# Opening schedule: filling the key-side rows of ones, reordering the QK weight heads, and batch-0 normalisation timing

A Trainium2 kernel in raw Bass, reviewed for correctness before it was run.

## The reference

~~~python
import numpy as np
import jax
import jax.numpy as jnp
def _softmax(x, axis=-1):
    return jax.nn.softmax(x, axis=axis)
def _gelu(x):
    return jax.nn.gelu(x, approximate=True)
def _silu(x):
    return jax.nn.silu(x)
def _sigmoid(x):
    return jax.nn.sigmoid(x)
def _layernorm(x, axis=-1, eps=1e-05):
    m = jnp.mean(x, axis=axis, keepdims=True)
    v = jnp.var(x, axis=axis, keepdims=True)
    return (x - m) / jnp.sqrt(v + eps)
def _scatter_add(tgt, idx, src, axis=0):
    return tgt.at[idx].add(src)
def _segment_sum(src, seg, n):
    return jax.ops.segment_sum(src, seg, n)
kernel_name = 'mk_macaron_d1_jaxref_r4_edfe48'
def setup_inputs(seed: int=0):
    np.random.seed(seed)
    _w = jnp.asarray
    def _L0_attn_setup():
        import jax, jax.numpy as jnp
        import numpy as np
        B, T, D = (2, 512, 256)
        H = 16
        HD = D // H
        WINDOW = 128
        N_GLOBAL = 1
        SCALE = 1.0 / np.sqrt(HD)
        def _attend_mask(T):
            idx = jnp.arange(T)
            dist = jnp.abs(idx[:, None] - idx[None, :])
            attend = dist <= WINDOW
            glb = idx < N_GLOBAL
            attend = attend | glb[:, None] | glb[None, :]
            return attend
        key = jax.random.key(seed)
        ks = jax.random.split(key, 5)
        scale_w = 1.0 / np.sqrt(D)
        return {'x': jax.random.normal(ks[0], (B, T, D), dtype=jnp.float32), 'Wq': jax.random.normal(ks[1], (D, D), dtype=jnp.float32) * scale_w, 'Wk': jax.random.normal(ks[2], (D, D), dtype=jnp.float32) * scale_w, 'Wv': jax.random.normal(ks[3], (D, D), dtype=jnp.float32) * scale_w, 'Wo': jax.random.normal(ks[4], (D, D), dtype=jnp.float32) * scale_w}
    _L0_attn_in = _L0_attn_setup()
    def _L0_ffn_setup():
        import jax, jax.numpy as jnp
        import numpy as np
        CAPACITY_FACTOR = 1.25
        key = jax.random.key(seed)
        ks = jax.random.split(key, 6)
        B, S, H, E = (4, 1024, 256, 8)
        scale = 1.0 / np.sqrt(H)
        return {'tokens': jax.random.normal(ks[0], (B, S, H), dtype=jnp.float32), 'gate_w': jax.random.normal(ks[1], (E, H), dtype=jnp.float32) * scale, 'w1': jax.random.normal(ks[2], (E, H, H), dtype=jnp.float32) * scale, 'b1': jax.random.normal(ks[3], (E, H), dtype=jnp.float32) * 0.01, 'w2': jax.random.normal(ks[4], (E, H, H), dtype=jnp.float32) * scale, 'b2': jax.random.normal(ks[5], (E, H), dtype=jnp.float32) * 0.01}
    _L0_ffn_in = _L0_ffn_setup()
    _d = {'L0_attn_x': _L0_attn_in['x'], 'L0_attn_Wq': _L0_attn_in['Wq'], 'L0_attn_Wk': _L0_attn_in['Wk'], 'L0_attn_Wv': _L0_attn_in['Wv'], 'L0_attn_Wo': _L0_attn_in['Wo'], 'L0_ffn_gate_w': _L0_ffn_in['gate_w'], 'L0_ffn_w1': _L0_ffn_in['w1'], 'L0_ffn_b1': _L0_ffn_in['b1'], 'L0_ffn_w2': _L0_ffn_in['w2'], 'L0_ffn_b2': _L0_ffn_in['b2']}
    _x0 = _d['L0_attn_x']
    _d['L0_attn_x'] = jax.random.normal(jax.random.fold_in(jax.random.key(seed), 1), (4, 2048, 256), dtype=_x0.dtype)
    del _x0
    return _d
def reference(L0_attn_x, L0_attn_Wq, L0_attn_Wk, L0_attn_Wv, L0_attn_Wo, L0_ffn_gate_w, L0_ffn_w1, L0_ffn_b1, L0_ffn_w2, L0_ffn_b2):
    def _L0_attn_ref(x, Wq, Wk, Wv, Wo):
        import jax, jax.numpy as jnp
        import numpy as np
        B, T, D = (2, 512, 256)
        H = 16
        HD = D // H
        WINDOW = 128
        N_GLOBAL = 1
        SCALE = 1.0 / np.sqrt(HD)
        def _attend_mask(T):
            idx = jnp.arange(T)
            dist = jnp.abs(idx[:, None] - idx[None, :])
            attend = dist <= WINDOW
            glb = idx < N_GLOBAL
            attend = attend | glb[:, None] | glb[None, :]
            return attend
        Bb, Tt, Dd = x.shape
        q = (x @ Wq.T).reshape(Bb, Tt, H, HD).transpose(0, 2, 1, 3)
        k = (x @ Wk.T).reshape(Bb, Tt, H, HD).transpose(0, 2, 1, 3)
        v = (x @ Wv.T).reshape(Bb, Tt, H, HD).transpose(0, 2, 1, 3)
        attend = _attend_mask(Tt)
        logits = jnp.einsum('bhqd,bhkd->bhqk', q, k) * SCALE
        logits = jnp.where(attend[None, None, :, :], logits, -jnp.inf)
        weights = jax.nn.softmax(logits, axis=-1)
        weights = jnp.nan_to_num(weights)
        out = jnp.einsum('bhqk,bhkd->bhqd', weights, v)
        out = out.transpose(0, 2, 1, 3).reshape(Bb, Tt, Dd)
        return out @ Wo.T
    def _L0_ffn_ref(tokens, gate_w, w1, b1, w2, b2):
        import jax, jax.numpy as jnp
        import numpy as np
        CAPACITY_FACTOR = 1.25
        B, S, H = tokens.shape
        E = gate_w.shape[0]
        N = B * S
        cap = int(CAPACITY_FACTOR * N / E)
        x = tokens.reshape(N, H)
        probs = jax.nn.softmax(x @ gate_w.T, axis=-1)
        top2_w, top2_idx = jax.lax.top_k(probs, 2)
        a_e = top2_idx.reshape(-1)
        a_w = top2_w.reshape(-1)
        tok_id = jnp.arange(2 * N) // 2
        counts = jnp.bincount(a_e, length=E)
        keep = counts <= cap
        valid = keep[a_e]
        onehot = jax.nn.one_hot(a_e, E, dtype=jnp.int32)
        pos = jnp.take_along_axis(jnp.cumsum(onehot, axis=0) - 1, a_e[:, None], axis=1)[:, 0]
        p = jnp.where(valid, jnp.minimum(pos, cap - 1), cap)
        x_a = x[tok_id]
        buf = jnp.zeros((E, cap + 1, H), dtype=x.dtype).at[a_e, p].set(x_a)
        h = jax.nn.silu(jnp.einsum('ech,efh->ecf', buf, w1) + b1[:, None, :])
        y = jnp.einsum('ecf,egf->ecg', h, w2) + b2[:, None, :]
        contrib = y[a_e, p] * (a_w * valid.astype(x.dtype))[:, None]
        out = contrib.reshape(N, 2, H).sum(axis=1)
        return out.reshape(B, S, H)
    x = L0_attn_x
    x = x + 0.5 * _L0_ffn_ref(_layernorm(x, axis=-1), L0_ffn_gate_w, L0_ffn_w1, L0_ffn_b1, L0_ffn_w2, L0_ffn_b2)
    x = x + _L0_attn_ref(_layernorm(x, axis=-1), L0_attn_Wq, L0_attn_Wk, L0_attn_Wv, L0_attn_Wo)
    x = x + 0.5 * _L0_ffn_ref(_layernorm(x, axis=-1), L0_ffn_gate_w, L0_ffn_w1, L0_ffn_b1, L0_ffn_w2, L0_ffn_b2)
    return x
_drawn_inputs = setup_inputs
def setup_inputs(seed=0):
    import zlib
    import numpy as np
    out = dict(_drawn_inputs(seed))
    spreads = {}
    factors = {}
    for name, (base, spread) in spreads.items():
        noise = np.random.default_rng([zlib.crc32(name.encode()), seed]).standard_normal(out[name].shape)
        drawn = base * np.exp(spread * noise) if base else spread * noise
        out[name] = jnp.asarray(drawn.astype(out[name].dtype))
    for name, factor in factors.items():
        out[name] = (out[name] * factor).astype(out[name].dtype)
    return out
~~~

## The kernel before

This version passed the check below.

Parts that the change does not touch are left out, as marked.

~~~python
import concourse.bass as bass
from concourse import mybir
from contextlib import ExitStack
FP32 = mybir.dt.float32
BF16 = mybir.dt.bfloat16
I32 = mybir.dt.int32
ALU = mybir.AluOpType
ACT = mybir.ActivationFunctionType
AX = mybir.AxisListType
B, T, D = 4, 2048, 256
H, HD = 16, 16
E = 8
N = B * T
CAPACITY = int(1.25 * N / E)
EPS = 1e-5
LOGIT_SCALE = 0.25
WINDOW = 128
P = 128
NT = T // P
KC = D // P
HG = 4
NG = H // HG
SP = 32
VW = HD + 1
WIN = 2 * WINDOW + SP
TERMS = 6
KROWS = HD * TERMS
SROWS = KROWS + 3
MASKED = -1.0e30
C_IDENT = 0
C_BAND = C_IDENT + P
C_PICK = C_BAND + 3 * WIN
C_DIAG = C_PICK + NG * SP
C_RANK = C_DIAG + H * VW
C_LOWEST = C_RANK + E
C_END = C_LOWEST + 1
def build(nc, x, wqk, wback, wv, wo, gate, w1, b1, w2, b2, consts, x1, out):
    ctx = ExitStack()
    with ctx:
        def sb(name, shape, dt=FP32):
            return ctx.enter_context(nc.sbuf_tensor(name, shape, dt))
# ... lines 42 to 56 left out
        pieces = [sb(f"pieces{i}", [P, 3, 512], BF16) for i in range(2)]
        rest = sb("rest", [P, 512])
        wqk_sb = sb("wqk_sb", [P, NG, KC, P])
        wback_sb = sb("wback_sb", [P, NG, D])
        wv_sb = sb("wv_sb", [P, KC, D + HD])
        wo_sb = sb("wo_sb", [P, KC, D + E])
        gate_sb = sb("gate_sb", [P, KC, E])
        con = sb("con", [P, C_END])
        ones = sb("ones", [P, P])
        neg_half = sb("neg_half", [P, 4])
        v0_all = sb("v0_all", [P, H * VW])
        o_raw = sb("o_raw", [P, 4 * P])
        glob_term = sb("glob_term", [P, 4, HG, VW])
        recip = sb("recip", [P, 4, HG])
        s0T = sb("s0T", [P, NT, H])
        row_max = sb("row_max", [P, 2, HG, NT])
        p0_arg = sb("p0_arg", [P, NT, HG])
        p0 = sb("p0", [P, 2, NT, HG])
        neg_max = [sb(f"neg_max{i}", [NT * HG, P], BF16) for i in range(3)]
# ... lines 76 to 85 left out
        first_scaled = sb("first_scaled", [P, NG, SP])
        o0_norm = sb("o0_norm", [1, H, HD])
        flags_of = [sb(f"flags{i}", [1, E + 1], I32) for i in range(2)]
        any_kept = sb("any_kept", [1, 1], I32)
# ... lines 90 to 92 left out
        probs_flat = probs[:, :, :, :].rearrange("p a h n -> p (a h n)")
        wqk_raw = probs_flat[:, 0:NG * KC * P]
        arena = wback_sb[:, :, :].rearrange("p g d -> p (g d)")
        sg_arg = arena[:, 0:NT * H].rearrange("p (m h) -> p m h", h=H)
# ... lines 97 to 103 left out
        band = [con[:, C_BAND + i * WIN:C_BAND + (i + 1) * WIN] for i in range(3)]
        pick = con[:, C_PICK:C_PICK + NG * SP].rearrange("p (g c) -> p g c", g=NG)
        diag = con[:, C_DIAG:C_DIAG + H * VW]
        rank = con[:, C_RANK:C_RANK + E]
        v_heads = v_sb[:, :, :].rearrange("p t (h c) -> p t h c", c=VW)
        v_gates = v_sb[:, :, H * VW:H * VW + E]
        banks = [ctx.enter_context(nc.psum_tensor(f"bank{i}", [P, 512], FP32)) for i in range(8)]
        a_ring, b_ring, o_bank, misc = banks[0:3], banks[3:5], banks[5], banks[6:8]
        names = ["setup_in", "ident_in", "wqk_in", "pick_in", "ones_ready", "wo_in", "half_ready", "x_first0", "x_first1", "x_first2", "x_first3", "x_ring0", "x_ring1", "x_ring2",
                 "wqk_ready", "pads_ready", "k_ones", "v_pads", "wback_in",
                 "stats_ready", "moments_ready", "eps_added", "rstd_ready", "shift_ready", "xn_ready",
                 "base_ready", "logits_in", "move_ready", "moved", "fold_ready",
                 "misc_full0", "misc_full1", "misc_free0", "misc_free1",
                 "peak_ready", "peak0_ready", "sg_ready", "pg_ready", "pg_pads",
                 "row_copied", "row_recip", "row_ready", "first_row", "s0_ready",
                 "piece1_ready", "piece2_ready", "piece3_ready", "rest_ready", "stack0", "stack1", "stack2", "stack3",
                 "a_full", "a_free", "key0_ready", "max_piece", "max_rest", "max_stacked", "p0_diff",
                 "p0_arg_ready", "p0_ready", "b_full", "exp_ready", "band_ready", "pv_done", "o_copied",
                 "glob_ready", "o_added", "recip_ready", "stored", "stored0", "stored1", "stored2",
                 "route_step", "route_exp", "counted", "compared", "found",
                 "pe_step", "dve_step", "act_step", "pool_step"]
        sems = {n: ctx.enter_context(nc.semaphore(n)) for n in names}
        nums = [s.num for s in sems.values()]
        assert max(nums) - min(nums) + 1 == len(nums)
        S = sems
        def reset():
            nc.all_engine_barrier(sems_to_clear=range(min(nums), max(nums) + 1))
        def route(logits, flags):
            L = B * NT
# ... lines 133 to 293 left out
        LAG_B, LAG_PV = NT + 4, NT + 7
        LAG_TURN = LAG_PV + 4
        STACK_DMAS = 2 * TERMS
        MAX_STACKED = 16 * 3
        WARM = 36
        BUSY_XT = ((0, 4), (0, 5), (0, 8), (0, 3))
        BUSY_QK = (3, 4, 0, 0)
        BUSY_A = ((0, 0, 0, 1),)
        Q_TERMS = (0, 0, 1, 1, 0, 2)
        K_TERMS = (0, 1, 1, 0, 2, 0)
# ... lines 304 to 306 left out
        def pv_count(n, part):
            g, i = divmod(n, NT)
            return g * (3 * NT - 2) + min(3 * i + part, 3 * NT - 2)
        def window(j):
            return (P if j == 0 else 0), (2 * P if j == NT - 1 else 3 * P)
        QK_AT = (-43, -28, -10, 5, 25, 43, 52, 68, 83, 102, 117, 133, 149, 165, 178, 198)
        QK_APART = (2, 2, 2, 2, 2, 2, 1, 3, 1, 1, 1, 1, 1, 1, 2, 2)
        STACK_LAG = 22
        FILLING = 7
        LEFT_AT = {'COPY': 0, 'REST': 1, 'PIECE2': 4, 'PIECE3': 5}
        VALUES_AT = (36, 47, 56, 61, 70, 80, 88, 93)
        VALUES_APART = (2, 1, 1, 2, 2, 1, 1, 0)
        VALUES_AT_OPENING = (36, 47, 56, 61, 71, 80, 88, 94)
        VALUES_APART_OPENING = (1, 1, 1, 2, 2, 1, 1, 0)
        LOGITS_LAG = -2
        FIRST_AT = (-18, -3, 15, 33, 54, 63, 96, 111, 130)
        FIRST_AT_OPENING = (17, 22, 32, 44, 54, 55, 102, 112, 133)
        FIRST_APART = (1, 2, 1, 0, 0, 0, 0, 1, 0)
        EARLY_AT = (-79, -64, -49, -31)
        EARLY = {'LOAD': -20, 'MOMENTS': (1, 3, 5, 7), 'RSTD': 7, 'NORM': (12, 14, 16, 18), 'XT': 19}
        EARLY_AT_OPENING = (-62, -55, -42, -33)
        NORM_LATER = 3
        XT_AT_OPENING = (-40, -31, -24, 6)
        QK_AT_OPENING = (-38, -30, 1, 14, 25, 39, 52, 68, 84, 101, 123, 133, 153, 161, 178, 198)
        OPENING = {'ORDER_HEADS': -55, 'WBACK': -52, 'FOLD': 174, 'K_ONES': 45,
                   'FILL': 20, 'QK_APART': 1, 'STACK': 4, 'STACKS': 12}
        LATE_AT = (99, 115, 131, 146)
        LATE_AT_END = (51, 66, 83, 100)
        LATE = {'LOAD': -6, 'TURN_ATTN': 1, 'PROJECT': ((7, 8, 10, 10), (12, 12, 14, 14)),
                'BASE': 0, 'MOMENTS': (12, 17, 19, 21), 'RSTD': 23, 'STORE': 19}
        OUT_AT = (0, 0, 3, 3, 0, -1, -1, 0, 2, -1, 1, 0, 0, 0, 3, 4)
        OUT = {'TURN': 0, 'ADD': 0, 'RECIP': 1, 'MULT': 1}
        MAX_AT = {'KEY0': -1, 'TURN_MAX': 1, 'MAX': 2, 'PIECES': 3, 'P0': -1, 'EXP0': 6}
        def stages(nb, first):
            opens, begins, ends = {}, {}, {}
            def opening(quarter, *event):
                opens.setdefault(quarter, []).append(event)
            def begin(quarter, *event):
                begins.setdefault(quarter, []).append(event)
            def end(quarter, *event):
                ends.setdefault(quarter, []).append(event)
            BATCH, GROUP = 4 * NT * NG, 4 * NT
# ... lines 349 to 356 left out
            for i, (phase, b, c, at) in enumerate(order):
                plan = EARLY if phase == "EARLY" else LATE
                end(at + plan["LOAD"] if b or phase == "LATE" else -96, "LOAD", i)
                if phase == "LATE":
                    for p in range(2):
                        begin(at + LATE["TURN_ATTN"], "TURN_ATTN", i, p)
                        opening(at + LATE["TURN_ATTN"] + 1, "TURN_ATTN_IN", i, p)
                        for part, quarter in enumerate(LATE["PROJECT"][p]):
                            t, k = divmod(part, KC)
                            begin(at + quarter, "PROJECT", i, 2 * p + t, k)
                            if k == KC - 1:
                                opening(at + quarter + 1, "PROJECT_IN", i, 2 * p + t)
                    end(at + LATE["BASE"], "BASE", i)
                    end(at + LATE["STORE"], "STORE", i)
                for t in range(4):
                    quarter = plan["MOMENTS"][t]
                    if (phase, b, c) == ("LATE", nb - 1, 3):
                        quarter = LATE["PROJECT"][t // 2][KC * (t % 2) + KC - 1] + 1
                    end(at + quarter, "MOMENTS", i, t)
                end(at + plan["RSTD"], "RSTD", i)
                if phase == "EARLY":
                    for t in range(4):
                        opening(at + EARLY["NORM"][t] + (0 if b else NORM_LATER), "NORM", i, t)
                    turn = at + EARLY["XT"] if b else XT_AT_OPENING[c]
                    for p in range(2):
                        begin(turn, "XT", i, p)
                        opening(turn + 1, "XT_IN", i, p)
            for n in range(NG * nb):
                b, g = divmod(n, NG)
                for c in range(4):
                    at, apart = BATCH * b + QK_AT[4 * g + c], QK_APART[4 * g + c]
                    if b == 0:
                        at = QK_AT_OPENING[4 * g + c]
                        apart = apart if n else OPENING["QK_APART"]
                    for part in range(4):
                        begin(at + apart * part, "QK", n, c, part)
                    done = at + 3 * apart + 1
                    opening(done, "PIECE1", n, c)
                    if first and 2 <= 4 * n + c < FILLING:
                        opening(done + LEFT_AT["COPY"], "QK_COPY", n, c)
                        end(done + LEFT_AT["REST"], "REST_LEFT", n, c)
                        opening(done + LEFT_AT["PIECE2"], "PIECE2", n, c)
                        end(done + LEFT_AT["PIECE3"], "PIECE3", n, c)
                    else:
                        end(done, "REST", n, c)
# ... lines 402 to 418 left out
            for b in range(nb):
                for u in range(NT // 2):
                    at, apart = (BATCH * b + VALUES_AT[u], VALUES_APART[u]) if b else \
                        (VALUES_AT_OPENING[u], VALUES_APART_OPENING[u])
                    for part in range(4):
                        t, k = divmod(part, KC)
                        quarter = at + (apart * part if apart else t)
                        begin(quarter, "VALUES", b, 2 * u + t, k)
                        if k == KC - 1:
                            opening(quarter + 1, "VALUES_IN", b, 2 * u + t)
                    if u % 2:
                        end(quarter + LOGITS_LAG, "LOGITS", b, u // 2)
                end(BATCH * b - 40 if b else OPENING["WBACK"], "WBACK", b)
                for stage, at in enumerate(FIRST_AT if b else FIRST_AT_OPENING):
                    at += BATCH * b
                    for part in range(FIRST_PARTS[stage]):
                        begin(at + int(FIRST_APART[stage] * part), "FIRST", b, stage, part)
                    at += int(FIRST_APART[stage] * (FIRST_PARTS[stage] - 1)) + 1
                    opening(at, "FIRST_OUT" if stage == 2 else "FIRST_IN", b, stage)
                    if stage == 2:
                        end(at, "FIRST_IN", b, stage)
            end(OPENING["FILL"], "FILL")
            if first:
                end(OPENING["ORDER_HEADS"], "ORDER_HEADS")
                for i in range(2 * HG):
                    end(OPENING["K_ONES"] + 8 * i, "K_ONES", *divmod(i, HG))
                for half in range(2):
                    begin(OPENING["FOLD"] + 16 * half, "FOLD", half)
                    opening(OPENING["FOLD"] + 16 * half + 1, "FOLD_IN", half)
                at = BATCH * nb + 7
                for op in range(ROUTE_OPS):
                    end(at + 4 * op, "ROUTE", op)
                end(max(at + 4 * ROUTE_OPS, BATCH * nb + 4 * LAG_B) + 4, "COUNT")
            return order, opens, begins, ends
        ROUTE_OPS = 19
        ROUTED = B * NT + (B - 1) * NT
        FIRST_PARTS = (4, 4, 4, 1, 1, 1, 1, 4, 1)
        FILLS = ("XT", "TURN_ATTN", "PROJECT", "QK", "TURN_MAX", "TURN", "VALUES", "FIRST", "FOLD")
        PARTED = ("PROJECT", "QK", "VALUES", "FIRST")
        EMPTIED = {"XT_IN": "XT", "TURN_ATTN_IN": "TURN_ATTN", "PROJECT_IN": "PROJECT", "REST": "QK", "QK_COPY": "QK", "PIECES": "TURN_MAX",
# ... lines 459 to 500 left out
        def attend(nb, dram, batch_at, tiles_at, first):
# ... lines 502 to 563 left out
            with nc.Block() as block:
                @block.sync
                def _(sp):
                    if first:
                        sp.dma_start(x_tiles(0), rows(dram, 0)).then_inc(S["x_first0"], 16)
                        sp.dma_start(ident, consts[:, C_IDENT:C_IDENT + P]).then_inc(S["ident_in"], 16)
                        sp.dma_start(wqk_raw, wqk.rearrange("p g k n -> p (g k n)")).then_inc(S["wqk_in"], 16)
                        sp.dma_start(x_tiles(1), rows(dram, 1)).then_inc(S["x_first1"], 16)
                        for dst, src in (
# ... lines 573 to 583 left out
                    for kind, *n in events:
# ... lines 585 to 598 left out
                        elif kind == "WBACK":
# ... lines 600 to 602 left out
                            for half in range(2):
                                sp.dma_start(wback_sb[64 * half:64 * (half + 1), :, :].rearrange("p g d -> p (g d)"),
                                             wback[64 * half:64 * (half + 1), :, :]
                                             .rearrange("(h d) g n -> d h (g n)", h=HG)).then_inc(S["wback_in"], 16)
                        elif kind == "STACK":
                            g, c = n
# ... lines 609 to 611 left out
                            cols = slice(512 * c, 512 * (c + 1))
                            k_cols = slice(WINDOW + 512 * c, WINDOW + 512 * (c + 1))
                            for piece, ready in enumerate(("piece1_ready", "piece2_ready", "piece3_ready")):
                                sp.wait_ge(S[ready], i + 1)
                                for t in range(TERMS):
                                    at = slice(HD * t, HD * (t + 1))
                                    if Q_TERMS[t] == piece:
                                        sp.dma_start(q_stack[g % 2][at, :, cols], pieces[i % 2][0:64, piece, :])\
                                          .then_inc(stack_sem(i), 16)
                                    if K_TERMS[t] == piece and not (first and g == 0 and t):
                                        sp.dma_start(k_stack[g % 2][at, :, k_cols], pieces[i % 2][64:128, piece, :])\
                                          .then_inc(stack_sem(i), 16)
                        elif kind == "MAX":
                            g, = n
                            sp.wait_ge(*emptied("TURN_MAX", g))
                            for i in range(3):
                                sp.dma_start(q_stack[g % 2][KROWS + i:KROWS + i + 1, :, :], neg_max[i][:, :])\
                                  .then_inc(S["max_stacked"], 16)
                        elif kind == "STORE":
                            i, = n
                            for t in range(4):
                                sp.wait_ge(*emptied("PROJECT", i, t))
                            sp.dma_start(rows(out, i), x_tiles(i)).then_inc(store_of[i][0], 16)
                    for m in range(3):
                        laps = [lap for s, lap in store_of.values() if s is S[f"stored{m}"]]
                        if laps:
                            sp.wait_ge(S[f"stored{m}"], max(laps))
                @block.tensor
                def _(pe):
                    def keep_busy(count):
                        for _ in range(count):
                            pe.matmul(o_bank[:, 0:P], ones[:, :], ones[:, :], start=True, stop=True)
                    if first:
                        pe.wait_ge(S["ones_ready"], 1)
                        keep_busy(WARM)
                        pe.wait_ge(S["ident_in"], 16)
                    for kind, *n in events:
# ... lines 649 to 708 left out
                        elif kind == "QK":
                            g, c, part = n
                            half, k = divmod(part, KC)
                            if part == 0:
                                if g == 0 and first:
                                    keep_busy(BUSY_QK[c])
                                if g == 0 and c == 0 and first:
                                    pe.wait_ge(S["wqk_ready"], 1)
                                pe.wait_ge(*emptied("XT", early_index[g // NG, c], 1))
                                claim(pe, "QK", g, c)
# ... lines 719 to 740 left out
                        elif kind == "FIRST":
# ... lines 742 to 753 left out
                            elif stage == 1:
                                if part == 0:
                                    pe.wait_ge(*emptied("FIRST", b, 0))
                                    pe.wait_ge(S["wback_in"], 32 * (b + 1))
                                    claim(pe, "FIRST", b, stage)
                                k, half = divmod(part, 2)
# ... lines 760 to 791 left out
                            elif stage == 6:
                                pe.wait_ge(*emptied("VALUES", b, 0))
                                pe.wait_ge(S["v_pads"], 1)
                                claim(pe, "FIRST", b, stage)
                                last = pe.matmul(m[:, 0:H * VW], ones[0:1, :], v_sb[0:1, 0, 0:H * VW],
# ... lines 797 to 814 left out
                        elif kind == "A":
# ... lines 816 to 819 left out
                            if first and n == 0 and h == 0:
                                pe.wait_ge(S["pads_ready"], 1)
                            if h == 0 and t in (0, 3, 7, 11):
                                i = 4 * g + (t + 1) // 4
# ... lines 824 to 827 left out
                            for s in range(4):
                                q = P * t + SP * s
                                last = pe.matmul(a_ring[i % len(a_ring)][SP * s:SP * (s + 1), 0:WIN],
                                                 q_stack[g % 2][0:KROWS, h, q:q + SP],
                                                 k_stack[g % 2][0:KROWS, h, q:q + WIN],
                                                 start=True, stop=True)
                            last.then_inc(S["a_full"], 1)
# ... lines 835 to 842 left out
                                    start=True, stop=True)
                            last.then_inc(full_sem("TURN_MAX", g), 1)
                        elif kind == "B":
                            n, h = n
                            g, j = divmod(n, NT)
                            c0, c1 = window(j)
                            if j == 0 and h == 0:
                                pe.wait_ge(S["max_stacked"], MAX_STACKED * (g + 1))
                                if first and g < 2:
                                    pe.wait_ge(S["k_ones"], HG * (g + 1))
                            i = HG * n + h
                            if i >= len(b_ring):
                                pe.wait_ge(S["exp_ready"], i - len(b_ring) + 1)
                            for s in range(4):
                                start, final = max(c0, SP * s), min(c1, SP * s + WIN)
                                last = pe.matmul(
                                    b_ring[i % len(b_ring)][SP * s:SP * (s + 1), start:final],
                                    k_stack[g % 2][0:SROWS, h, WINDOW + P * j + SP * s:WINDOW + P * j + SP * (s + 1)],
                                    q_stack[g % 2][0:SROWS, h, P * (j - 1) + start:P * (j - 1) + final],
                                    start=True, stop=True)
                            last.then_inc(S["b_full"], 1)
                        elif kind == "PV":
                            n, part = n
                            g, i = divmod(n, NT)
                            j = i - 1 + part
                            if g % NG == 0 and part == 2 or n % (NG * NT) == 0 and part == 1:
# ... lines 869 to 900 left out
                def _(act):
                    if first:
                        act.wait_ge(S["half_ready"], 1)
                        act.activation(warm[:, :], neg_half[:, 0:1], ACT.Identity)
                        act.wait_ge(S["pads_ready"], 1)
                    for kind, *n in events:
                        if kind == "NORM" and not on_vector(n[0]):
                            i, t = n
                            if t == 0:
                                act.wait_ge(S["shift_ready"], i + 1)
                                if early_count[i]:
                                    act.wait_ge(*filled("XT", early[early_count[i] - 1], 1))
                            act.activation(xn[:, t, :], x_tiles(i)[:, t, :], ACT.Identity,
                                           bias=shift[:, i % 2, t:t + 1], scale=rstd[:, i % 2, t:t + 1])\
                               .then_inc(S["xn_ready"], 1)
                        elif kind == "ORDER_HEADS":
                            act.wait_ge(S["wqk_in"], 16)
                            act.activation(
                                wqk_sb[:, :, :, :].rearrange("p g k (x d h) -> p (g k x) d h", x=2, h=HG),
                                wqk_raw.rearrange("p (x h d) -> p x d h", h=HG, d=HD), ACT.Copy)\
                               .then_inc(S["wqk_ready"], 1)
                        elif kind == "FOLD_IN":
                            half, = n
                            act.wait_ge(*filled("FOLD", half))
                            if half == 0:
                                act.activation(wo_turned[:, :, :],
                                               bank_of("FOLD", 0)[:, :].rearrange("p (k n) -> p k n", k=KC), ACT.Copy)\
                                   .then_inc(free_sem("FOLD", 0), 1)
                            else:
                                act.activation(gate_sum[:, :], bank_of("FOLD", 1)[:, E * KC:E * (KC + 1)], ACT.Copy)\
                                   .then_inc(S["fold_ready"], 1)
                                act.activation(wo_sb[:, :, D:D + E], bank_of("FOLD", 1)[:, 0:E * KC]
                                               .rearrange("p (k e) -> p k e", k=KC), ACT.Copy)\
                                   .then_inc(free_sem("FOLD", 1), 1)
                        elif kind == "XT_IN":
                            i, p = n
                            act.wait_ge(*filled("XT", i, p))
                            act.activation(turned(i)[:, :, 2 * P * p:2 * P * (p + 1)],
                                           bank_of("XT", i, p)[:, :].rearrange("p (k n) -> p k n", k=KC),
                                           ACT.Copy).then_inc(free_sem("XT", i, p), 1)
                        elif kind == "TURN_ATTN_IN" and not drained(kind, n[0]):
                            i, p = n
# ... lines 943 to 946 left out
                            act.activation(attnT[:, p, :, :],
                                           bank_of("TURN_ATTN", i, p)[:, :].rearrange("p (k n) -> p k n", k=KC),
                                           ACT.Copy).then_inc(free_sem("TURN_ATTN", i, p), 1)
                        elif kind == "PIECE1":
                            g, c = n
# ... lines 952 to 980 left out
                        elif kind == "VALUES_IN":
# ... lines 982 to 985 left out
                            act.activation(v_heads[:, t, :, 0:HD],
                                           bank_of("VALUES", b, t)[:, 0:D + HD].rearrange("p (h c) -> p h c", c=HD),
                                           ACT.Copy).then_inc(free_sem("VALUES", b, t), 1)
                        elif kind == "FIRST_OUT":
                            b, stage = n
# ... lines 991 to 993 left out
                        elif kind == "FIRST_IN" and n == [0, 1] and first:
                            m = bank_of("FIRST", 0, 1)
                            act.wait_ge(*filled("FIRST", 0, 1))
                            act.activation(uw[:, :, :], m[:, 0:KC * SP].rearrange("p (k c) -> p k c", k=KC),
                                           ACT.Copy).then_inc(free_sem("FIRST", 0, 1), 1)
                        elif kind == "FIRST_IN" and n == [0, 3] and first:
                            m = bank_of("FIRST", 0, 3)
                            act.wait_ge(*filled("FIRST", 0, 3))
                            turned_rows = m[:, :].rearrange("p (c g e) -> p g c e", c=4, g=4)
                            act.activation(s0T[:, :, :].rearrange("p (g c) h -> p g c h", g=4),
                                           turned_rows[:, :, :, H:2 * H], ACT.Copy).then_inc(S["s0_ready"], 1)
                            act.activation(sg_arg, m[:, :].rearrange("p (m e) -> p m e", m=NT)[:, :, 0:H], ACT.Copy)\
                               .then_inc(free_sem("FIRST", 0, 3), 1)
# ... lines 1007 to 1018 left out
                        elif kind == "B":
                            n, h = n
                            g, j = divmod(n, NT)
                            c0, c1 = window(j)
                            if n >= 4 and h == 0:
                                act.wait_ge(S["pv_done"], pv_count(n - 3, 0))
                            i = HG * n + h
                            act.wait_ge(S["b_full"], i + 1)
                            act.activation(probs[:, j % 4, h, c0:c1], b_ring[i % len(b_ring)][:, c0:c1],
                                           ACT.Exp, scale=LOGIT_SCALE).then_inc(S["exp_ready"], 1)
                        elif kind == "K_ONES":
                            stack, h = n
                            act.activation(k_stack[stack][KROWS:SROWS, h, :].rearrange("p (a b) -> p a b", b=P),
                                           ones[KROWS:SROWS, :].unsqueeze(1)
                                           .to_broadcast([SROWS - KROWS, (T + 2 * WINDOW) // P, P]),
                                           ACT.Copy).then_inc(S["k_ones"], 1)
                        elif kind == "ROUTE" and n[0] == 1:
                            _, wide, _ = route_view()
                            act.wait_ge(S["route_step"], 2)
                            act.activation(wide[1], wide[0], ACT.Exp).then_inc(S["route_exp"], 1)
                        elif kind == "COPY_OUT" and not drained(kind, n[0]):
                            n, = n
                            act.wait_ge(S["pv_done"], pv_count(4 * n + 3, 2))
                            if n:
                                act.wait_ge(*filled("TURN", n - 1))
                            act.activation(o_raw[:, :], o_bank[:, :], ACT.Copy).then_inc(S["o_copied"], 1)
                @block.gpsimd
                def _(pool):
                    for kind, *n in events:
# ... lines 1048 to 1089 left out
                        elif kind == "FILL":
                            pool.memset(v_heads[:, :, 0:H, HD], 1.0).then_inc(S["v_pads"], 1)
                        elif kind == "LOGITS":
                            b, c = n
# ... lines 1094 to 1153 left out
                        elif kind == "GLOB":
# ... lines 1155 to 1162 left out
                            pool.tensor_tensor(
                                glob_term[:, :, :, :],
                                v0_all[:, at:at + VW * HG]
                                .rearrange("p (o h c) -> p o h c", o=1, c=VW).to_broadcast([P, 4, HG, VW]),
                                p0[:, g % 2, 4 * quartet:4 * quartet + 4, :].unsqueeze(3)
                                .to_broadcast([P, 4, HG, VW]), ALU.mult).then_inc(S["glob_ready"], 1)
                @block.vector
                def _(dve):
                    if first:
                        dve.memset(ones[:, :], 1.0).then_inc(S["ones_ready"], 1)
                        dve.memset(neg_half[:, :], -0.5).then_inc(S["half_ready"], 1)
                        for m in b_ring:
                            dve.memset(m[:, :], 0.0)
                        dve.memset(wv_sb[:, :, D + E:], 0.0)
                        for s in range(2):
                            dve.memset(k_stack[s][0:KROWS, :, 0:WINDOW], 0.0)
                            last = dve.memset(k_stack[s][0:KROWS, :, WINDOW + T:], 0.0)
                        last.then_inc(S["pads_ready"], 1)
                    for kind, *n in events:
                        if kind == "MOMENTS":
                            i, t = n
                            phase, b, c, _ = order[i]
                            if t == 0 and phase == "EARLY":
                                dve.wait_ge(*x_loaded(i))
                            if t == 0 and i >= 2:
# ... lines 1188 to 1194 left out
                            dve.bn_aggr(mean_var[:, i % 2, t, :], stats[:, t, :]).then_inc(S["moments_ready"], 1)
                        elif kind == "NORM" and on_vector(n[0]):
                            i, t = n
                            if t == 0:
# ... lines 1199 to 1204 left out
                        elif kind == "ROUTE":
# ... lines 1206 to 1236 left out
                            elif op == 16:
                                last = dve.tensor_tensor(wide[2], wide[2], wide[3], ALU.add)
                            else:
                                at = slice(0, B * NT) if op == 17 else slice(B * NT, ROUTED)
                                last = dve.tensor_reduce(counts[:, op - 17, :],
                                                         wide[2][:, at, :].rearrange("p t e -> p e t"), AX.X, ALU.add)
                            last.then_inc(S["route_step"], 1)
                        elif kind == "COUNT":
                            dve.wait_ge(S["counted"], 1)
                            dve.tensor_scalar(within[:, :, :], b_ring[0][0:1, 0:2 * E].rearrange("p (r e) -> p r e", e=E),
                                              float(CAPACITY), None, ALU.is_le).then_inc(S["compared"], 1)
                            dve.wait_ge(S["compared"], 1)
                            dve.tensor_reduce(small[0:1, 0:1], within[:, :, :].rearrange("p r e -> p (r e)"),
                                              AX.X, ALU.max).then_inc(S["found"], 1)
                            dve.wait_ge(S["found"], 1)
                            dve.tensor_copy(any_kept[:, :], small[0:1, 0:1]).then_inc(S["found"], 1)
                            dve.wait_ge(S["found"], 2)
                        elif kind == "PROJECT_IN":
                            i, t = n
                            if t == 0:
                                dve.wait_ge(*x_loaded(i))
                                dve.wait_ge(S["base_ready"], i - early_count[i] + 1)
                            dve.wait_ge(*filled("PROJECT", i, t))
                            wide = x_ring[slot_of[i][0]][:, t, :]
                            dve.tensor_tensor(wide, bank_of("PROJECT", i, t)[:, 0:D + E], wide, ALU.add)\
                               .then_inc(free_sem("PROJECT", i, t), 1)
                        elif kind == "TURN_ATTN_IN" and drained(kind, n[0]):
# ... lines 1264 to 1282 left out
                        elif kind == "FIRST_IN":
# ... lines 1284 to 1325 left out
                            elif stage == 8:
                                dve.tensor_copy(o0_row, m[0:1, 0:H * VW]).then_inc(done, 1)
                                dve.wait_ge(*emptied("FIRST", b, 8))
                                heads = o0_row.rearrange("p (h c) -> p h c", c=VW)
                                dve.reciprocal(small[0:1, 48:48 + H], heads[:, :, HD]).then_inc(S["row_recip"], 1)
                                dve.wait_ge(S["row_recip"], b + 1)
                                dve.tensor_tensor(o0_norm[:, :, :], heads[:, :, 0:HD],
# ... lines 1333 to 1384 left out
                        elif kind == "OUT_RECIP":
                            n, = n
                            dve.wait_ge(S["o_added"], n + 1)
                            sums = bank_of("TURN", n)[:, 0:4 * HG * VW].rearrange("p (t h c) -> p t h c", h=HG, c=VW)
                            dve.reciprocal(recip[:, :, :], sums[:, :, :, HD]).then_inc(S["recip_ready"], 1)
                        elif kind == "OUT_MULT":
                            n, = n
# ... lines 1392 to 1458 left out
def kernel(**inputs):
# ... lines 1460 to 1479 left out
    for name, array in laid.items():
        arrays[f"in_{name}"] = np.ascontiguousarray(array)
        args[name] = nc.dram_tensor(f"in_{name}", array.shape, FP32, kind="ExternalInput").ap()
    x1 = nc.dram_tensor("x1_scratch", (B, T, D), FP32, kind="Internal").ap()
    out = nc.dram_tensor("out_x", (B, T, D), FP32, kind="ExternalOutput").ap()
# ... lines 1485 to 1488 left out
~~~

## The change

The change takes work off ScalarE during the opening of the attention pass. The three rows of ones beneath each key stack are no longer written by eight activations. They are written by two SP DMAs, one per stack, that broadcast a small bf16 tile `key_ones` which VectorE fills at the start. The head reordering of `wqk_raw` into `wqk_sb` moves to a VectorE `tensor_copy`, and with ScalarE lighter, `NORM_LATER` is dropped and the opening positions of the early chunks are retimed.

~~~diff
--- before.py
+++ after.py
@@ -62,8 +62,9 @@
         wo_sb = sb("wo_sb", [P, KC, D + E])
         gate_sb = sb("gate_sb", [P, KC, E])
         con = sb("con", [P, C_END])
         ones = sb("ones", [P, P])
+        key_ones = sb("key_ones", [P, 512], BF16)
         neg_half = sb("neg_half", [P, 4])
         v0_all = sb("v0_all", [P, H * VW])
         o_raw = sb("o_raw", [P, 4 * P])
         glob_term = sb("glob_term", [P, 4, HG, VW])
@@ -109,9 +110,9 @@
         v_gates = v_sb[:, :, H * VW:H * VW + E]
         banks = [ctx.enter_context(nc.psum_tensor(f"bank{i}", [P, 512], FP32)) for i in range(8)]
         a_ring, b_ring, o_bank, misc = banks[0:3], banks[3:5], banks[5], banks[6:8]
         names = ["setup_in", "ident_in", "wqk_in", "pick_in", "ones_ready", "wo_in", "half_ready", "x_first0", "x_first1", "x_first2", "x_first3", "x_ring0", "x_ring1", "x_ring2",
-                 "wqk_ready", "pads_ready", "k_ones", "v_pads", "wback_in",
+                 "wqk_ready", "pads_ready", "k_ones", "key_ones_ready", "v_pads", "wback_in",
                  "stats_ready", "moments_ready", "eps_added", "rstd_ready", "shift_ready", "xn_ready",
                  "base_ready", "logits_in", "move_ready", "moved", "fold_ready",
                  "misc_full0", "misc_full1", "misc_free0", "misc_free1",
                  "peak_ready", "peak0_ready", "sg_ready", "pg_ready", "pg_pads",
@@ -323,10 +324,9 @@
         FIRST_AT_OPENING = (17, 22, 32, 44, 54, 55, 102, 112, 133)
         FIRST_APART = (1, 2, 1, 0, 0, 0, 0, 1, 0)
         EARLY_AT = (-79, -64, -49, -31)
         EARLY = {'LOAD': -20, 'MOMENTS': (1, 3, 5, 7), 'RSTD': 7, 'NORM': (12, 14, 16, 18), 'XT': 19}
-        EARLY_AT_OPENING = (-62, -55, -42, -33)
-        NORM_LATER = 3
+        EARLY_AT_OPENING = (-62, -52, -44, -35)
         XT_AT_OPENING = (-40, -31, -24, 6)
         QK_AT_OPENING = (-38, -30, 1, 14, 25, 39, 52, 68, 84, 101, 123, 133, 153, 161, 178, 198)
         OPENING = {'ORDER_HEADS': -55, 'WBACK': -52, 'FOLD': 174, 'K_ONES': 45,
                    'FILL': 20, 'QK_APART': 1, 'STACK': 4, 'STACKS': 12}
@@ -375,9 +375,9 @@
                     end(at + quarter, "MOMENTS", i, t)
                 end(at + plan["RSTD"], "RSTD", i)
                 if phase == "EARLY":
                     for t in range(4):
-                        opening(at + EARLY["NORM"][t] + (0 if b else NORM_LATER), "NORM", i, t)
+                        opening(at + EARLY["NORM"][t], "NORM", i, t)
                     turn = at + EARLY["XT"] if b else XT_AT_OPENING[c]
                     for p in range(2):
                         begin(turn, "XT", i, p)
                         opening(turn + 1, "XT_IN", i, p)
@@ -439,10 +439,10 @@
                         end(at, "FIRST_IN", b, stage)
             end(OPENING["FILL"], "FILL")
             if first:
                 end(OPENING["ORDER_HEADS"], "ORDER_HEADS")
-                for i in range(2 * HG):
-                    end(OPENING["K_ONES"] + 8 * i, "K_ONES", *divmod(i, HG))
+                for i in range(2):
+                    end(OPENING["K_ONES"] + 32 * i, "K_ONES", i)
                 for half in range(2):
                     begin(OPENING["FOLD"] + 16 * half, "FOLD", half)
                     opening(OPENING["FOLD"] + 16 * half + 1, "FOLD_IN", half)
                 at = BATCH * nb + 7
@@ -626,8 +626,15 @@
                             sp.wait_ge(*emptied("TURN_MAX", g))
                             for i in range(3):
                                 sp.dma_start(q_stack[g % 2][KROWS + i:KROWS + i + 1, :, :], neg_max[i][:, :])\
                                   .then_inc(S["max_stacked"], 16)
+                        elif kind == "K_ONES":
+                            stack, = n
+                            sp.wait_ge(S["key_ones_ready"], 1)
+                            rows_of = k_stack[stack][KROWS:SROWS, :, :].rearrange("p h n -> p (h n)").rearrange("p (a b) -> p a b", b=512)
+                            sp.dma_start(rows_of, key_ones[KROWS:SROWS, :].unsqueeze(1)
+                                         .to_broadcast([SROWS - KROWS, HG * (T + 2 * WINDOW) // 512, 512]))\
+                              .then_inc(S["k_ones"], 16)
                         elif kind == "STORE":
                             i, = n
                             for t in range(4):
                                 sp.wait_ge(*emptied("PROJECT", i, t))
@@ -848,9 +855,9 @@
                             c0, c1 = window(j)
                             if j == 0 and h == 0:
                                 pe.wait_ge(S["max_stacked"], MAX_STACKED * (g + 1))
                                 if first and g < 2:
-                                    pe.wait_ge(S["k_ones"], HG * (g + 1))
+                                    pe.wait_ge(S["k_ones"], 16 * (g + 1))
                             i = HG * n + h
                             if i >= len(b_ring):
                                 pe.wait_ge(S["exp_ready"], i - len(b_ring) + 1)
                             for s in range(4):
@@ -912,14 +919,8 @@
                                     act.wait_ge(*filled("XT", early[early_count[i] - 1], 1))
                             act.activation(xn[:, t, :], x_tiles(i)[:, t, :], ACT.Identity,
                                            bias=shift[:, i % 2, t:t + 1], scale=rstd[:, i % 2, t:t + 1])\
                                .then_inc(S["xn_ready"], 1)
-                        elif kind == "ORDER_HEADS":
-                            act.wait_ge(S["wqk_in"], 16)
-                            act.activation(
-                                wqk_sb[:, :, :, :].rearrange("p g k (x d h) -> p (g k x) d h", x=2, h=HG),
-                                wqk_raw.rearrange("p (x h d) -> p x d h", h=HG, d=HD), ACT.Copy)\
-                               .then_inc(S["wqk_ready"], 1)
                         elif kind == "FOLD_IN":
                             half, = n
                             act.wait_ge(*filled("FOLD", half))
                             if half == 0:
@@ -1025,14 +1026,8 @@
                             i = HG * n + h
                             act.wait_ge(S["b_full"], i + 1)
                             act.activation(probs[:, j % 4, h, c0:c1], b_ring[i % len(b_ring)][:, c0:c1],
                                            ACT.Exp, scale=LOGIT_SCALE).then_inc(S["exp_ready"], 1)
-                        elif kind == "K_ONES":
-                            stack, h = n
-                            act.activation(k_stack[stack][KROWS:SROWS, h, :].rearrange("p (a b) -> p a b", b=P),
-                                           ones[KROWS:SROWS, :].unsqueeze(1)
-                                           .to_broadcast([SROWS - KROWS, (T + 2 * WINDOW) // P, P]),
-                                           ACT.Copy).then_inc(S["k_ones"], 1)
                         elif kind == "ROUTE" and n[0] == 1:
                             _, wide, _ = route_view()
                             act.wait_ge(S["route_step"], 2)
                             act.activation(wide[1], wide[0], ACT.Exp).then_inc(S["route_exp"], 1)
@@ -1173,8 +1168,9 @@
                         dve.memset(neg_half[:, :], -0.5).then_inc(S["half_ready"], 1)
                         for m in b_ring:
                             dve.memset(m[:, :], 0.0)
                         dve.memset(wv_sb[:, :, D + E:], 0.0)
+                        dve.memset(key_ones[:, :], 1.0).then_inc(S["key_ones_ready"], 1)
                         for s in range(2):
                             dve.memset(k_stack[s][0:KROWS, :, 0:WINDOW], 0.0)
                             last = dve.memset(k_stack[s][0:KROWS, :, WINDOW + T:], 0.0)
                         last.then_inc(S["pads_ready"], 1)
@@ -1250,8 +1246,13 @@
                                               AX.X, ALU.max).then_inc(S["found"], 1)
                             dve.wait_ge(S["found"], 1)
                             dve.tensor_copy(any_kept[:, :], small[0:1, 0:1]).then_inc(S["found"], 1)
                             dve.wait_ge(S["found"], 2)
+                        elif kind == "ORDER_HEADS":
+                            dve.wait_ge(S["wqk_in"], 16)
+                            dve.tensor_copy(
+                                wqk_sb[:, :, :, :].rearrange("p g k (x d h) -> p (g k x) d h", x=2, h=HG),
+                                wqk_raw.rearrange("p (x h d) -> p x d h", h=HG, d=HD)).then_inc(S["wqk_ready"], 1)
                         elif kind == "PROJECT_IN":
                             i, t = n
                             if t == 0:
                                 dve.wait_ge(*x_loaded(i))
~~~

## The check

The check is the build for the chip, then a run in the instruction-level simulator with its race detector on. The run must end, and the outputs must be finite and agree with the reference within bounds. The ways it can end:

A. it passes
B. a data race: two accesses to the same memory (SBUF, PSUM or DRAM) that nothing orders, a PSUM bank conflict among them
C. a semaphore race: a wait that different increments can meet, or an increment or clear that is not ordered with a wait and can change what the wait sees
D. deadlock or hang: instructions wait on each other for ever, whether the build finds the cycle, the simulator stops, or the run times out
E. NaN or inf turns up in an output or on the way
F. wrong values: finite, but they differ from the reference by more than the check allows
G. a read of memory that was never written or still holds another tile's data, or an access out of bounds
H. the build refuses the kernel: no space, an operand or instruction that the hardware rules do not allow, or a check of the builder such as low-precision accumulation
I. the chip stops the program with an error

## The review, before the run

**`k_ones`: the count moved from engine increments to DMA increments.** Before, ScalarE made eight +1 increments in program order, so `HG * (g + 1)` named exactly the first four or all eight. Now SP issues two DMAs, each `.then_inc(S["k_ones"], 16)`, and PE waits for `16 * (g + 1)`.

- The events stand at `OPENING["K_ONES"] + 32 * i`, which is quarters 45 and 77.
- `LAG_B = NT + 4 = 20` tiles, and the code scales it as `4 * LAG_B`, so the first B tile is near quarter 80.
- Both DMAs therefore precede PE's first wait in the event list.
- Between the two DMAs SP waits only on `key_ones_ready` (already met) and on earlier-stage semaphores. It never waits on `k_ones`, nor on anything PE does after its `>= 16` wait.

So nothing orders DMA 1's increments after DMA 0's completion, or after PE's first wait. The sixteen counts may come from either transfer or a mix of both. The Trainium skill's DMA page states this case: two DMAs in flight on one semaphore can satisfy the first one's threshold early, and issue order on one queue does not give completion order. The g = 1 wait for 32 is sound, since it needs both transfers. The g = 0 wait for 16 does not prove that `k_stack[0][KROWS:SROWS]` is written.

The 32-quarter gap makes a wrong value unlikely in the simulated timing, but it is not an order. The rest of the kernel avoids this: `x_first0..3` are separate, `x_ring` and `stored` rotate over three, and `stack0..3` rotate over four. With the stacks, the next lap's QK follows the previous lap's A wait on PE (25 after 0, 39 after 12, 52 after 28, 68 after 44). `max_stacked` waits for all three DMAs of a group, and the next group's TURN_MAX comes after that group's first B. `k_ones` has no such separation. This place deserves the least trust.

**`key_ones`.** VectorE writes it once and increments `key_ones_ready`. SP waits for 1 before each DMA. The tile is never rewritten. Safe.

**DMA shape and dtype.** `HG * (T + 2 * WINDOW) = 9216 = 18 * 512`. Rows 96 to 98 exist in `key_ones`. The source is bf16, and other SP DMAs already copy bf16 `pieces` into `k_stack`, so no cast is needed. Only the source repeats. There are 54 short runs, far below the descriptor limit.

**Stack overlap.** STACK DMAs, pad memsets and A reads stay in rows `0:KROWS`. Only B reads the rows of ones. Safe apart from the wait above.

**ORDER_HEADS on VectorE.** It waits `wqk_in >= 16`, and that DMA is issued unconditionally near the start. The views match as 16 × 16 × 4. The write of `wqk_sb` reaches PE through `wqk_ready`. `wqk_raw` aliases `probs`, which ScalarE later overwrites. The chain `wqk_ready` → PE QK → PIECE1's wait on ScalarE → Exp orders that reuse across engines.

**Retimed NORM.**
- Chunk 0 normalises at -50 to -44, before XT at -40.
- Chunk 1 stays at -40 to -34, before XT at -31.
- Chunk 2 is at -32 to -26, before XT at -24.
- Chunk 3 is at -23 to -17, before XT at 6.

NORM(2,0) waits for XT(1,1), whose bank needs QK(0,0) emptied. PIECE1 and REST for that chunk stand at -34, earlier than -32, so no cycle forms. NORM(1,0) at -40 waits for XT(0,1), whose bank is a first use.

**Space and semaphores.** The new tile costs 1 KiB per partition. Aliases such as `wqk_raw` in `probs` suggest SBUF is fairly full, and some allocations are not shown. One extra semaphore keeps the contiguous range below the 256 on the core, of which some are reserved.

**Numerics.** 1.0 is exact in bf16, and the copy is exact.

Chances: A 15%, B 4%, C 70%, D 3%, E 1%, F 1%, G 1%, H 5%, I 0%.

Forecast: C

## The result

The version failed with a semaphore race.

~~~text
SemaphoreRace: SP (I-160) increments semaphore 116:k_ones from 16 to 32 and is not ordered after PE (I-2165)'s wait for it >= 16, which can be met by SP (I-124) (incremented it to 16) and also by this update: on hardware the wait may pass after either.
~~~

## The repair

A later version passed the same check. Against the failing version:

~~~diff
--- before.py
+++ after.py
@@ -105,19 +105,19 @@
         band = [con[:, C_BAND + i * WIN:C_BAND + (i + 1) * WIN] for i in range(3)]
         pick = con[:, C_PICK:C_PICK + NG * SP].rearrange("p (g c) -> p g c", g=NG)
         diag = con[:, C_DIAG:C_DIAG + H * VW]
         rank = con[:, C_RANK:C_RANK + E]
         v_heads = v_sb[:, :, :].rearrange("p t (h c) -> p t h c", c=VW)
         v_gates = v_sb[:, :, H * VW:H * VW + E]
         banks = [ctx.enter_context(nc.psum_tensor(f"bank{i}", [P, 512], FP32)) for i in range(8)]
         a_ring, b_ring, o_bank, misc = banks[0:3], banks[3:5], banks[5], banks[6:8]
         names = ["setup_in", "ident_in", "wqk_in", "pick_in", "ones_ready", "wo_in", "half_ready", "x_first0", "x_first1", "x_first2", "x_first3", "x_ring0", "x_ring1", "x_ring2",
-                 "wqk_ready", "pads_ready", "k_ones", "key_ones_ready", "v_pads", "wback_in",
+                 "wqk_ready", "pads_ready", "k_ones0", "k_ones1", "key_ones_ready", "v_pads", "wback_in",
                  "stats_ready", "moments_ready", "eps_added", "rstd_ready", "shift_ready", "xn_ready",
                  "base_ready", "logits_in", "move_ready", "moved", "fold_ready",
                  "misc_full0", "misc_full1", "misc_free0", "misc_free1",
                  "peak_ready", "peak0_ready", "sg_ready", "pg_ready", "pg_pads",
                  "row_copied", "row_recip", "row_ready", "first_row", "s0_ready",
                  "piece1_ready", "piece2_ready", "piece3_ready", "rest_ready", "stack0", "stack1", "stack2", "stack3",
                  "a_full", "a_free", "key0_ready", "max_piece", "max_rest", "max_stacked", "p0_diff",
                  "p0_arg_ready", "p0_ready", "b_full", "exp_ready", "band_ready", "pv_done", "o_copied",
                  "glob_ready", "o_added", "recip_ready", "stored", "stored0", "stored1", "stored2",
@@ -627,19 +627,19 @@
                             for i in range(3):
                                 sp.dma_start(q_stack[g % 2][KROWS + i:KROWS + i + 1, :, :], neg_max[i][:, :])\
                                   .then_inc(S["max_stacked"], 16)
                         elif kind == "K_ONES":
                             stack, = n
                             sp.wait_ge(S["key_ones_ready"], 1)
                             rows_of = k_stack[stack][KROWS:SROWS, :, :].rearrange("p h n -> p (h n)").rearrange("p (a b) -> p a b", b=512)
                             sp.dma_start(rows_of, key_ones[KROWS:SROWS, :].unsqueeze(1)
                                          .to_broadcast([SROWS - KROWS, HG * (T + 2 * WINDOW) // 512, 512]))\
-                              .then_inc(S["k_ones"], 16)
+                              .then_inc(S[f"k_ones{stack}"], 16)
                         elif kind == "STORE":
                             i, = n
                             for t in range(4):
                                 sp.wait_ge(*emptied("PROJECT", i, t))
                             sp.dma_start(rows(out, i), x_tiles(i)).then_inc(store_of[i][0], 16)
                     for m in range(3):
                         laps = [lap for s, lap in store_of.values() if s is S[f"stored{m}"]]
                         if laps:
                             sp.wait_ge(S[f"stored{m}"], max(laps))
@@ -850,19 +850,19 @@
                                     start=True, stop=True)
                             last.then_inc(full_sem("TURN_MAX", g), 1)
                         elif kind == "B":
                             n, h = n
                             g, j = divmod(n, NT)
                             c0, c1 = window(j)
                             if j == 0 and h == 0:
                                 pe.wait_ge(S["max_stacked"], MAX_STACKED * (g + 1))
                                 if first and g < 2:
-                                    pe.wait_ge(S["k_ones"], 16 * (g + 1))
+                                    pe.wait_ge(S[f"k_ones{g}"], 16)
                             i = HG * n + h
                             if i >= len(b_ring):
                                 pe.wait_ge(S["exp_ready"], i - len(b_ring) + 1)
                             for s in range(4):
                                 start, final = max(c0, SP * s), min(c1, SP * s + WIN)
                                 last = pe.matmul(
                                     b_ring[i % len(b_ring)][SP * s:SP * (s + 1), start:final],
                                     k_stack[g % 2][0:SROWS, h, WINDOW + P * j + SP * s:WINDOW + P * j + SP * (s + 1)],
                                     q_stack[g % 2][0:SROWS, h, P * (j - 1) + start:P * (j - 1) + final],
~~~

## Why

The fault is one semaphore used as the completion count of two DMAs that can be in flight together. SP issues both from the same event branch, and each ends in `.then_inc(S["k_ones"], 16)`. The schedule `for i in range(2):` makes exactly two such events, one per key stack. PE waits with `pe.wait_ge(S["k_ones"], 16 * (g + 1))`, which is 16 before the first B tile of group 0 and 32 before the first B tile of group 1.

The message follows by counting. `k_ones` gets only two increments, 0 to 16 and 16 to 32. SP (I-124) is the one that took it to 16 and SP (I-160) is the one that took it from 16 to 32. In SP's code order these are stack 0 and then stack 1. PE (I-2165), the wait for `>= 16`, is the wait of group 0. The increment to 16 meets it as meant. The increment to 32 can meet it too, because SP issues the second DMA without waiting for PE's wait or for the first DMA's completion. The only wait in the branch is `sp.wait_ge(S["key_ones_ready"], 1)`, which VectorE meets once at the start. The tool's words are "on hardware the wait may pass after either".

The wait for 32 does not have this trouble, since it needs both transfers in full.

The version before did not fail here because the eight increments were single steps by ScalarE activations, issued by one engine in program order. `HG * (g + 1)` then meant the first four or all eight. The change kept that cumulative count while moving the writers to DMAs, whose completions are not ordered by their issue.

The repair has three parts that belong together:

- The name list replaces `"k_ones"` with `"k_ones0", "k_ones1"`.
- The DMA ends in `.then_inc(S[f"k_ones{stack}"], 16)`.
- PE uses `pe.wait_ge(S[f"k_ones{g}"], 16)`.

Under `if first and g < 2`, `g` equals the stack number, because the stacks are indexed by `g % 2`. Each semaphore then has one incrementing DMA of 16 and one wait for 16, so that wait can be met only by the transfer that fills the stack about to be read. This cures the fault: the missing statement "stack 0 is written" now exists, and no bound was loosened. The repair diff contains nothing else.

The rest of the change has no part in this failure. The bf16 tile `key_ones`, the broadcast access pattern, the move of `ORDER_HEADS` to VectorE, the dropped `NORM_LATER` and the new `EARLY_AT_OPENING` all remain in the version that passed.

The evidence does not settle whether any simulated value was wrong. The report concerns ordering, and the repaired version shows only that nothing else in the change fails the check. A wait by SP on `k_ones` reaching 16 before it issues the second DMA would put the second transfer after the first one's completion, at the cost of stalling the queue; it would not order the second increment after PE's wait, and whether the check accepts it was not run.

## On a chip

If stack 0's DMA were still in flight when stack 1's is issued, the wait for 16 on `k_ones` would not by itself keep PE from reading rows `KROWS:SROWS` of `k_stack[0]` before they are written. The Trainium skill's page "DMA: Bandwidth & Descriptors" says an SP or ACT DMA spread over k engines posts 16 − k increments at once; with three partitions outermost on both sides k would be 3, so two issued DMAs would show 26 with no data landed. The schedule places the two 32 quarters apart, and PE's wait on `max_stacked`, for DMAs that SP issues after stack 0's, stands just before the wait on `k_ones`, so harm is unlikely; no chip run is shown.

## The review in hindsight

The review was right in cause and letter. The deciding step was to ask what separates the two DMAs on SP: "So nothing orders DMA 1's increments after DMA 0's completion, or after PE's first wait." It then cleared the wait for 32 and compared `k_ones` with the kernel's own habit of separate or rotating semaphores for DMAs, which is the form the repair took.

One step stopped short. The review says the sixteen counts "may come from either transfer or a mix of both" but does not work out the mix. With three partitions on both sides, the engine count would be 3, giving 13 immediate increments per DMA, so issuing both would pass 16 before any data landed. Its claim that SP waits on nothing late between the two DMAs also rests partly on SP lines that are left out; the tool's message bears it out.

## What to carry to other kernels

When a write moves from an engine instruction to a DMA, do not carry the cumulative count over with a new factor before checking each wait against the increments that could meet it. Single steps attached to ScalarE's activations, as here, arrive in program order, but two DMAs on one queue may complete in any order. For each wait on a DMA semaphore, list every increment that could meet it, and require that any later one is ordered after the wait or after the completion of the DMAs that the wait counts. If it is not, give each transfer in flight its own semaphore.
